# A change to a kernel

A Trainium2 kernel in raw Bass. Each change is traced through the code before it is run; then its result is given, and at the end why.

## The inputs

The reference program's inputs, by name, type and shape:

~~~text
x: float32 [8, 64, 128, 128]
L0_conv_ds_w3: float32 [4, 64, 64, 3, 3]
L0_conv_ds_b3: float32 [4, 64]
L0_conv_ds_w1: float32 [4, 64, 64]
L0_conv_ds_b1: float32 [4, 64]
L0_conv_kg_w1: float32 [8, 16]
L0_conv_kg_b1: float32 [8]
L0_conv_kg_w2: float32 [144, 8]
L0_conv_kg_b2: float32 [144]
L0_conv_lk_filter: float32 [16, 16, 13, 13]
L0_conv_fus_w: float32 [64, 64]
L0_conv_fus_b: float32 [64]
L0_conv_fin_w: float32 [64, 64]
L0_conv_fin_b: float32 [64]
L1_conv_w3: float32 [64, 64, 3, 3]
L1_conv_b3: float32 [64]
L1_conv_w5: float32 [64, 64, 5, 5]
L1_conv_b5: float32 [64]
L1_conv_wr: float32 [64, 10, 1, 1]
L1_conv_br: float32 [64]
~~~

## The kernel

This version passes the check below. Parts that the changes do not touch are left out, as marked.

~~~python
from contextlib import ExitStack
import numpy as np
import concourse.bass as bass
from concourse import mybir
F32 = mybir.dt.float32
F32R = mybir.dt.float32r
ALU = mybir.AluOpType
ACT = mybir.ActivationFunctionType
AX = mybir.AxisListType
P = 128
B, C, H, W = 8, 64, 128, 128
ATT = 16
NI = C - ATT
# ... lines 14 to 16 left out
NPAIR = H // 2
NPB, NCB = 7, 4
DYN = [(pb, cb) for pb in (2, 3, 4) for cb in (1, 2)]
ND = len(DYN)
# ... lines 21 to 23 left out
def slot(dr, dc):
    return (dc // 2) * 4 + dr * 2 + dc % 2
def par(r):
    return slice((1 - r) * C, (2 - r) * C)
PIX = [(dr, dc) for dr in range(2) for dc in range(4)]
class Steps:
    def __init__(self, sem, per_image):
        self.sem, self.per, self.n = sem, per_image, 0
# ... lines 32 to 41 left out
def conv_kernel(nc, x, w3t, w1t, w1, b3, b1, kgw1t, kgb1, kgw2, kgb2, lkt, fus, fusb, fint, finb,
# ... lines 43 to 45 left out
    with ExitStack() as ctx:
        def sb(name, shape, dt=F32, stack=ctx):
            return stack.enter_context(nc.sbuf_tensor(name, shape, dt))
        def sem(name, stack=ctx):
            return stack.enter_context(nc.semaphore(name))
        def psum(name, shape):
            return ctx.enter_context(nc.psum_tensor(name, shape, F32))
        ps_main = psum("ps_main", [P, 2, 512])
# ... lines 54 to 58 left out
        lk_h = sb("lk_h", [P, NPB, NCB, P], F32R)
        lk_l = sb("lk_l", [P, NPB, NCB, P], F32R)
        lk_base = sb("lk_base", [P, ND, P])
# ... lines 62 to 64 left out
        gar = sb("gar", [P, C])
# ... lines 66 to 89 left out
        stat = sb("stat", [P, 16, 6])
        passed = sem("passed")
        def alone(eng):
            eng.sem_inc(passed, 1)
        with ExitStack() as st:
            s_ld = sem("s_ld", st)
            s_lks = sem("s_lks", st)
            s_zero = sem("s_zero", st)
            s_hi = sem("s_hi", st)
            s_lo = sem("s_lo", st)
            s_mm = sem("s_mm", st)
            s_cp = sem("s_cp", st)
            lks = sb("lks", [P, 14, 16, ATT], stack=st)
# ... lines 103 to 109 left out
            gti = sb("gti", [NI, 2, C], stack=st)
# ... lines 111 to 119 left out
            l1_z = sem("l1_z", st)
            l1_ld = sem("l1_ld", st)
            steps = Steps(sem("l1_s", st), 200)
# ... lines 123 to 130 left out
            for r in range(2):
                hp = slice(r * C, r * C + C)
# ... lines 133 to 139 left out
            NLD = len(loads)
            pieces = [(pb, dr, dc) for pb in range(NPB) for dr, dc in PIX]
            with nc.Block() as block:
                @block.sync
                def _(sp):
                    with nc.allow_non_contiguous_dma(reason="small weight layouts"):
# ... lines 146 to 150 left out
                        for r in range(2):
                            hp = slice(r * C, r * C + C)
                            sp.dma_start(wrs[hp, :], wr).then_inc(l1_ld, 16)
                            for k, v in enumerate((c3b, c5b, br)):
                                sp.dma_start(bb[hp, k:k + 1], v.rearrange("(c a) -> c a", a=1)).then_inc(l1_ld, 16)
                        for d, s in loads:
                            sp.dma_start(d, s).then_inc(s_ld, 16)
                        sp.wait_ge(s_zero, 1)
                        for dr, dc in PIX:
                            q = slot(dr, dc) * ATT
                            sp.dma_start(lks[q:q + ATT, 1 - dr:14 - dr, 3 - dc:16 - dc, :], lkt).then_inc(s_lks, 16)
                @block.gpsimd
# ... lines 163 to 168 stand in the diff
                    for pb, dr, dc in pieces:
# ... lines 170 to 175 stand in the diff
                    def step(ins):
                        steps.done(ins)
                        steps.wait(dve)
# ... lines 179 to 186 left out
                    for sh in range(3):
                        for sw in range(3):
# ... lines 189 to 198 left out
                            for r, w0, a in ((0, 2, 3), (1, 0, 0)):
                                hp = par(r)
                                if sw == w0:
                                    d = row_w[hp, 2 - sh:5 - sh, :]
                                    step(dve.tensor_tensor(d, d, tmp[hp, a, :, :], ALU.add))
                                    for side, h0, kx in ((0, 2, 2), (1, 0, 0)):
                                        if sh == h0:
                                            step(dve.tensor_scalar(cor_w[hp, side, :], tmp[hp, a, kx, :], -1.0,
                                                                   None, ALU.mult))
                    for blk in range(3):
                        for m in range(2):
                            step(dve.tensor_copy(tile5[:, blk, :, par(m)], c5[:, 2 * blk - m + 1, :, :]))
                            step(dve.tensor_copy(col_w[:, :, blk, par(m)], cls[:, :, 2 * blk - m + 1, :]))
# ... lines 212 to 217 stand in the diff
                    step(dve.scalar_tensor_tensor(out_b[:, :], wrs[:, 0:1], b_5, out_b[:, :], ALU.mult, ALU.add))
                    step(dve.memset(edge_b[:, :], 1.0))
                    for r, w0, pair in ((0, 2, 0), (1, 0, NPAIR - 1)):
                        hp = par(r)
                        step(dve.tensor_reduce(t[hp], wrs[hp, g(0, w0):g(2, w0) + 1:3], AX.X, ALU.add))
                        step(dve.tensor_scalar(edge_b[hp, 0:W], edge_b[hp, 0:W], t[hp], b_3[hp], ALU.mult, ALU.mult))
                    for side, h0 in ((0, 2), (1, 0)):
                        e = edge_b[:, W + side * NPAIR:W + side * NPAIR + NPAIR]
                        step(dve.tensor_reduce(t, wrs[:, g(h0, 0):g(h0, 2) + 1], AX.X, ALU.add))
                        step(dve.tensor_scalar(e, e, t, b_3, ALU.mult, ALU.mult))
                        for r, w0, pair in ((0, 2, 0), (1, 0, NPAIR - 1)):
# ... lines 229 to 248 stand in the diff
                        hp = slice(r * C, r * C + C)
                        dve.tensor_copy(idt[hp, :, r * C:r * C + C],
                                        ps_q[hp, 0, 0:LEVELS * C].rearrange("p (l o) -> p l o", o=C)).then_inc(s_cp, 1)
                    dve.tensor_tensor(bz[:, :], ps_q[:, 1, 0:1], finb_s[:, :], ALU.add).then_inc(s_cp, 1)
                    dve.wait_ge(s_cp, 5)
                    dve.tensor_copy(idt_h[:, :, :], idt[:, :, :]).then_inc(s_cp, 1)
                    dve.wait_ge(s_cp, 6)
                    dve.tensor_tensor(idt_l[:, :, :], idt[:, :, :], idt_h[:, :, :].bitcast(F32),
                                      ALU.subtract).then_inc(s_cp, 1)
                @block.tensor
                def _(pe):
                    pe.wait_ge(s_ld, 16 * NLD)
                    pe.matmul(ps_main[0:NI, 0, 0:P], fus_s[:, ATT:C], fin_s[:, :, :], start=True, stop=True)
                    pe.matmul(ps_main[:, 0, P:P + C], fus_r[:, :, :], fin_s[:, 0, :], start=True,
                              stop=True, skip_group_check=True).then_inc(s_mm, 1)
                    pe.wait_ge(s_cp, 2)
# ... lines 265 to 272 left out
                    mm.then_inc(s_mm, 1)
# ... lines 274 to 332 left out
        def chain_pooled(pe, image, parts, s_sum, s_chain):
            if s_sum is not None:
                s_sum.at(pe, image, s_sum.per)
            k = 0
            for lv, n in parts:
                mm = pe.matmul(ps_chain[0:ATT, k:k + n], w1a[:, lv, :], rsum[:, k:k + n], start=(k == 0),
                               stop=True, skip_group_check=True)
                k += n
            mm.then_inc(s_chain, 1)
        def chain_hidden(pe, image, n, nparts, s_pooled, s_chain):
            pe.wait_ge(s_pooled, nparts * (image + 1))
            alone(pe)
            pe.matmul(ps_chain[0:ATT // 2, 8:8 + n], kg1[:, :], pooled[:, 0:n], start=True, stop=True,
                      skip_group_check=True).then_inc(s_chain, 1)
        def chain_taps(pe, image, n, s_hdn, s_chain):
            pe.wait_ge(s_hdn, image + 1)
            for t in range(9):
                mm = pe.matmul(ps_chain[:, 16 + n * t:16 + n * t + n], kg2[:, t, :], hdn[:, 0:n],
                               start=(t == 0), stop=True, skip_group_check=True)
            mm.then_inc(s_chain, 1)
        def chain_pooled_dve(dve, image, parts, s_pooled, s_chain):
            dve.wait_ge(s_chain, 3 * image + 1)
            k = 0
            for lv, n in parts:
                side = SIDE.get(lv, H)
                dve.tensor_scalar(pooled[:, k:k + n], ps_chain[0:ATT, k:k + n], 1.0 / (side * side),
                                  b1a[0:ATT, lv:lv + 1], ALU.mult, ALU.add).then_inc(s_pooled, 1)
                k += n
# ... lines 361 to 364 left out
        def chain_act(act, image, n, s_chain, s_hdn):
            act.wait_ge(s_chain, 3 * image + 2)
            act.activation(hdn[:, 0:n], ps_chain[0:ATT // 2, 8:8 + n], ACT.Gelu, bias=kb1[:, 0:1]).then_inc(s_hdn, 1)
# ... lines 368 to 375 left out
        w3h = sb("w3h", [P, 3, 9, P], F32R, stack=st1)
        w3l = sb("w3l", [P, 3, 9, P], F32R, stack=st1)
# ... lines 378 to 390 left out
        with ExitStack() as st:
            def s1(name):
                return sem("p1_" + name, st)
# ... lines 394 to 396 left out
            xc = sb("xc", [P, 2, 8, W], stack=st)
            pl1 = sb("pl1", [P, prow[1], S1], stack=st)
            nh = sb("nh1", [P, LEN1], F32R, stack=st)
            nl = sb("nl1", [P, LEN1], F32R, stack=st)
# ... lines 401 to 403 left out
            fh = sb("fh1", [P, N1 + 6, NQ1 + 4], F32R, stack=st)
            fl = sb("fl1", [P, N1 + 6, NQ1 + 4], F32R, stack=st)
            z1 = sb("z1", [P, N1, S1], stack=st)
            lh = sb("lh1", [P, 512], F32R, stack=st)
            ll = sb("ll1", [P, 512], F32R, stack=st)
            rs = sb("rs1", [P, 4], stack=st)
# ... lines 410 to 419 stand in the diff
                a_g = sem("a_g", se)
                with nc.Block() as block:
                    @block.gpsimd
                    def _(pool):
                        for t in (nh, nl):
                            pool.memset(t[:, :].bitcast(F32), 0.0).then_inc(a_p, 1)
                        for t in (rh, rl, fh, fl):
                            pool.memset(t[:, :, :].bitcast(F32), 0.0).then_inc(a_p, 1)
# ... lines 428 to 443 stand in the diff
                        dve.memset(ga_l[:, :].bitcast(F32), 0.0).then_inc(a_b, 1)
                        dve.wait_ge(a_b, 4)
                        n = 0
                        for k in range(3):
# ... lines 448 to 450 left out
                            dve.tensor_tensor(fa_l[:, k, 112:128], w1a[:, k + 1, :],
                                              fa_h[:, k, 112:128].bitcast(F32), ALU.subtract).then_inc(a_b, 1)
                        for s in range(8):
                            o = slice(s * P + C, s * P + P)
                            dve.tensor_scalar(gst[:, :], gar[:, :], slm[:, s:s + 1], None, ALU.mult).then_inc(a_g, 1)
                            dve.wait_ge(a_g, n + 1)
                            dve.tensor_copy(ga_h[:, o], gst[:, :]).then_inc(a_g, 1)
                            dve.wait_ge(a_g, n + 2)
                            dve.tensor_tensor(ga_l[:, o], gst[:, :], ga_h[:, o].bitcast(F32),
                                              ALU.subtract).then_inc(a_g, 1)
# ... lines 461 to 470 stand in the diff
            Q = 2 + 8
            pieces = [(0, 8 + 2 * D1)] + [(8 * k + 2 * D1, 8 * k + 8 + 2 * D1) for k in range(1, NCH)]
            xc_full = [s1("xc_full0"), s1("xc_full1")]
# ... lines 474 to 485 left out
            qful, qfree = s1("qful"), s1("qfree")
            r_h = s1("r_h")
            r_l = s1("r_l")
            f_h = s1("f_h")
            f_z = s1("f_z")
            sums = Steps(s1("sums"), 1)
            pooled_s, chain, hdn_s, ker_s = s1("pooled"), s1("chain"), s1("hdn"), s1("ker")
# ... lines 493 to 502 left out
            with nc.Block() as block:
                @block.sync
                def _(sp):
# ... lines 506 to 508 left out
                    sp.sem_inc(qfree, 2)
                    sp.sem_inc(r_l, 2)
# ... lines 511 to 619 left out
                def _(dve):
# ... lines 621 to 625 left out
                    def prep_rest(i):
# ... lines 627 to 636 left out
                        for hf, r0 in ((0, 0), (1, D1 + N1)):
                            hp = slice(hf * C, hf * C + C)
# ... lines 639 to 697 left out
                def _(pe):
                    def body(i, last):
# ... lines 700 to 723 left out
                        between = {4: lambda: chain_hidden(pe, i, 1, 1, pooled_s, chain),
# ... lines 725 to 750 left out
        with ExitStack() as st:
            def s1(name):
                return sem("pb_" + name, st)
            order = (3, 2)
            NB = {lv: half[lv] // 2 for lv in order}
            NQ = {lv: SIDE[lv] // 4 for lv in order}
            NBQ = {lv: 2 * NB[lv] * NQ[lv] for lv in order}
            LEN = {lv: prow[lv] * plen[lv] + 2 * DIL[lv] for lv in order}
            pl = {lv: sb(f"pl{lv}", [P, G, prow[lv], SIDE[lv]], stack=st) for lv in order}
            nh = {lv: sb(f"nh{lv}", [P, G, LEN[lv]], F32R, stack=st) for lv in order}
            nl = {lv: sb(f"nl{lv}", [P, G, LEN[lv]], F32R, stack=st) for lv in order}
            rh = {lv: sb(f"rh{lv}", [P, G, half[lv], SIDE[lv] + 8], F32R, stack=st) for lv in order}
            rl = {lv: sb(f"rl{lv}", [P, G, half[lv], SIDE[lv] + 8], F32R, stack=st) for lv in order}
            fh = {lv: sb(f"fh{lv}", [P, G, half[lv] + 6, NQ[lv] + 4], F32R, stack=st) for lv in order}
            fl = {lv: sb(f"fl{lv}", [P, G, half[lv] + 6, NQ[lv] + 4], F32R, stack=st) for lv in order}
            z = {lv: sb(f"z{lv}", [P, G, half[lv], SIDE[lv]], stack=st) for lv in order}
            lh = {lv: sb(f"lh{lv}", [P, G, NBQ[lv]], F32R, stack=st) for lv in order}
            ll = {lv: sb(f"ll{lv}", [P, G, NBQ[lv]], F32R, stack=st) for lv in order}
# ... lines 769 to 773 left out
            items = [(lv, j) for lv in order for j in range(G)]
            NI1 = len(items)
            convs = [(3, None, ps_stat[:, 0:G * half[3] * SIDE[3]])] + [(2, j, ps_main[:, j, :]) for j in range(G)]
            relus = [(0, slice(j * 128, j * 128 + 128)) for j in range(G)] + [(1 - j, slice(0, 512)) for j in range(G)]
            rf_used = (0, 0, 0, G)
            Q = 4 + 16
            ps_lk = {3: ps_edge, 2: ps_more}
# ... lines 781 to 786 stand in the diff
            halo = {lv: s1(f"halo{lv}") for lv in order}
            n_h, n_l = s1("n_h"), s1("n_l")
            main = s1("main")
            mfree = s1("mfree")
            r_h = s1("r_h")
            r_l = s1("r_l")
            qful, qfree = s1("qful"), s1("qfree")
            f_h, f_z = s1("f_h"), s1("f_z")
            pooled_s, chain, hdn_s, ker_s = s1("pooled"), s1("chain"), s1("hdn"), s1("ker")
# ... lines 796 to 807 left out
            with nc.Block() as block:
                @block.sync
                def _(sp):
                    sp.sem_inc(mfree, 2 * G)
                    sp.sem_inc(r_l, 2 * G)
                    sp.sem_inc(qfree, 2)
# ... lines 814 to 826 left out
                    def store(g):
                        sp.wait_ge(qfree, 2 + Q * (g + 1))
# ... lines 829 to 833 left out
                    sp.wait_ge(zero, 2)
# ... lines 835 to 841 left out
                def _(pool):
# ... lines 843 to 846 left out
                    def norm(g):
                        for k, lv in enumerate(order):
                            pool.wait_ge(n_h, 2 * g + k + 1)
                            for j in range(G):
                                pool.tensor_tensor(nview(nl, lv)[:, j], pl[lv][:, j, :, :],
                                                   nview(nh, lv)[:, j].bitcast(F32), ALU.subtract).then_inc(n_l, 1)
                    def body(g, last):
                        for k, (lv, j) in enumerate(items):
                            pool.wait_ge(r_h, NI1 * g + k + 1)
                            s, (b, c) = SIDE[lv], relus[k]
                            pool.tensor_tensor(rl[lv][:, j, :, 2:2 + s],
                                               rf[:, b, c].rearrange("p (r c) -> p r c", c=s),
                                               rh[lv][:, j, :, 2:2 + s].bitcast(F32), ALU.subtract).then_inc(r_l, 1)
# ... lines 860 to 863 left out
                        pool.wait_ge(qfree, 2 + Q * g + 4)
                        alone(pool)
                        for lv in order:
                            n, q = half[lv], NQ[lv]
                            for t in (fh[lv], fl[lv]):
                                for j in range(G):
                                    pool.memset(t[0:C, j, 3:3 + n, 1:2].bitcast(F32), 0.0).then_inc(f_z, 1)
                                    pool.memset(t[C:P, j, 3:3 + n, 1 + q:2 + q].bitcast(F32), 0.0).then_inc(f_z, 1)
                        pool.wait_ge(f_z, 8 * G * (g + 1))
                        alone(pool)
                        if not last:
                            norm(g + 1)
                    for lv in order:
                        pool.memset(pl[lv][:, :, :, :], 0.0).then_inc(zero, 1)
# ... lines 878 to 889 stand in the diff
                    body(NG - 1, True)
                @block.scalar
                def _(act):
                    def norm(g):
                        for k, lv in enumerate(order):
                            act.wait_ge(halo[lv], 32 * G * (g + 1))
                            for j in range(G):
                                ins = act.activation(nview(nh, lv)[:, j], pl[lv][:, j, :, :], ACT.Identity)
                            ins.then_inc(n_h, 1)
                    def body(g, last):
                        for k, (lv, j) in enumerate(items):
                            act.wait_ge(main, 3 * g + (1 if lv == 3 else 2 + j))
                            act.wait_ge(r_l, 2 * G + NI1 * g + rf_used[k])
                            b, c = relus[k]
                            src = ps_stat[:, c] if lv == 3 else ps_main[:, j, :]
                            act.activation(rf[:, b, c], src, ACT.Relu, bias=b3p[:, lv:lv + 1],
                                           accum_out=rsum[:, k:k + 1]).then_inc(mfree, 1)
                        for k, lv in enumerate(order):
                            n, q = NB[lv], NQ[lv]
                            for hf in range(2):
                                act.wait_ge(qful, Q * g + 2 * k + hf + 1)
                                p0 = 3 + n * hf
                                ps = ps_q[:, hf, 0:G * n * (q + 2)].rearrange("p (g n q) -> p g n q", g=G, q=q + 2)
                                act.activation(fh[lv][:, :, p0:p0 + n, 1:q + 2], ps[:, :, :, 0:q + 1], ACT.Identity,
                                               bias=b1a[:, lv:lv + 1]).then_inc(f_h, 1)
                            if k == 0:
                                chain_act(act, g, NI1, chain, hdn_s)
                        if not last:
                            norm(g + 1)
                        for k, lv in enumerate(order):
# ... lines 920 to 926 stand in the diff
                    body(NG - 1, True)
                @block.vector
                def _(dve):
                    def norm(g):
# ... lines 931 to 935 left out
                        for k, lv in enumerate(order):
                            for j in range(G):
                                dst = pl[lv][:, j, DIL[lv]:DIL[lv] + half[lv], :]
                                src = dst if lv == 3 else p2[:, bass.ds(G * g + j, 1), :, :].rearrange(
# ... lines 940 to 942 left out
                    def body(g, last):
# ... lines 944 to 949 left out
                        for k, lv in enumerate(order):
                            n, q = NB[lv], NQ[lv]
                            for hf in range(2):
# ... lines 953 to 960 left out
                                ins.then_inc(qfree, 1)
# ... lines 962 to 972 left out
                        for k, lv in enumerate(order):
                            dve.wait_ge(l_h, 2 * g + k + 1)
                            o = ll[lv][:, :, :].rearrange("p g n -> p (g n)")
                            dve.tensor_tensor(o, ps_lk[lv][:, 0:G * NBQ[lv]],
                                              lh[lv][:, :, :].rearrange("p g n -> p (g n)").bitcast(F32),
                                              ALU.subtract).then_inc(l_l, 1)
                        dve.wait_ge(zst, 16 + 32 * G * g)
                        for k, lv in enumerate(order):
                            n, q = NB[lv], NQ[lv]
                            for p, (dr, dc) in enumerate(PIX):
                                u = 8 * k + p
                                dve.wait_ge(qful, Q * g + 4 + u + 1)
                                src = ps_q[:, p % 2, 0:G * n * q].rearrange("p (g n q) -> p g n q", g=G, q=q)
                                for j in range(G):
                                    dst = z[lv][:, j, dr::2, dc::4]
                                    if lv == 3:
                                        ins = dve.tensor_copy(dst, src[:, j])
                                    else:
                                        ins = dve.tensor_tensor(dst, src[:, j], z[3][:, j, :, dc // 2::2], ALU.add)
                                ins.then_inc(qfree, 1)
                            dve.wait_ge(qfree, 2 + Q * g + 4 + 8 * (k + 1))
                    for k, lv in enumerate(order):
# ... lines 995 to 1000 stand in the diff
                        body(g, False)
                    body(NG - 1, True)
                @block.tensor
                def _(pe):
                    def large(g, k):
                        lv = order[k]
# ... lines 1007 to 1009 left out
                        still = [(pb, cb) for pb in range(NPB) for cb in range(NCB) if (pb, cb) not in DYN]
                        for m, (pb, cb) in enumerate(still):
                            v = (slice(None), slice(None), slice(pb, pb + n), slice(cb, cb + q))
# ... lines 1013 to 1026 left out
                    def body(g, last):
# ... lines 1028 to 1040 left out
                        pe.wait_ge(r_l, 2 * G + NI1 * (g + 1))
                        pe.wait_ge(mfree, 2 * G + NI1 * (g + 1))
                        chain_pooled(pe, g, ((3, G), (2, G)), None, chain)
                        for k, lv in enumerate(order):
                            pe.wait_ge(qfree, Q * g + 2 * k + 2)
# ... lines 1046 to 1082 left out
        NW = NPAIR // 4
        with ExitStack() as st:
# ... lines 1085 to 1093 left out
            x1 = sb("x1", [P, NPAIR + 2, W], stack=st)
            fh = sb("fh0", [P, NPAIR + 6, 36], F32R, stack=st)
            fl = sb("fl0", [P, NPAIR + 6, 36], F32R, stack=st)
# ... lines 1097 to 1106 left out
            with ExitStack() as se:
# ... lines 1108 to 1114 left out
                with nc.Block() as block:
# ... lines 1116 to 1126 left out
                    def _(sp):
                        with nc.allow_non_contiguous_dma(reason="small weight layouts"):
                            sp.wait_ge(b_z, 1)
                            for r in range(2):
                                hp = slice(r * C, r * C + C)
# ... lines 1132 to 1137 left out
                    def _(dve):
# ... lines 1139 to 1147 left out
                        for dr, dc in PIX:
                            hp, q = par(dr), slot(dr, dc) * ATT
# ... lines 1150 to 1173 left out
            MAIN, Q = 36, 40
            QY = 3 * NW // 2
# ... lines 1176 to 1185 left out
            main, mfree, qful, qfree = s2("main"), s2("mfree"), s2("qful"), s2("qfree")
            r_h, r_l, x_z, f_h, f_z = s2("r_h"), s2("r_l"), s2("x_z"), s2("f_h"), s2("f_z")
            sums = Steps(s2("sums"), 1)
            pooled_s, chain, hdn_s, ker_s = s2("pooled"), s2("chain"), s2("hdn"), s2("ker")
            dyn = Steps(s2("dyn"), DSTEPS)
            l_h, bn = s2("l_h"), s2("bn")
# ... lines 1192 to 1197 left out
            def windows(eng, first, body, before={}):
                for w in range(first, 2):
                    body(w, w % 2, w // 2)
                with eng.Fori(1, NW // 2 - 1) as t:
                    for h in range(2):
                        body(2 * t + h, h, t)
                for w in range(NW - 2, NW):
                    if w in before:
                        before[w]()
                    body(w, w % 2, w // 2)
# ... lines 1208 to 1211 left out
            with nc.Block() as block:
                @block.sync
                def _(sp):
                    sp.sem_inc(mfree, 2)
                    sp.sem_inc(qfree, 3)
# ... lines 1217 to 1224 left out
                    def load(i):
                        sp.wait_ge(x_z, NW * (i + 1))
# ... lines 1227 to 1229 left out
                        with sp.Fori(0, NLOAD) as u:
                            sp.wait_ge(o_done, NW * i + 2 * u + 2)
# ... lines 1232 to 1241 left out
                def _(pool):
                    def stage_a(i, w, h, t):
                        pool.wait_ge(x_n, NW * i + w + (2 if is_last(w, 1) else 3))
                        v = x1[:, bass.ds(4 * w + 1, 4), :].rearrange("p a (b c) -> p (a b) c", c=2)
                        zz = zall[:, bass.ds(4 * w, 4), :].rearrange("p a b -> p (a b)").unsqueeze(2)
                        alone(pool)
                        pool.tensor_tensor(v, v, zz.to_broadcast([P, 256, 2]), ALU.add).then_inc(x_z, 1)
                        pool.wait_ge(r_h, NW * i + w + 1)
# ... lines 1250 to 1255 stand in the diff
                                           ALU.subtract).then_inc(y_l, 1)
                    def z_sum(i):
                        pool.wait_ge(z_full, 64 * (i + 1))
                        zz = z23[:, :, :].unsqueeze(3).to_broadcast([P, H // 4, W // 4, 2])
                        for r in range(2):
                            v = zall[:, r::2, :].rearrange("p a (b c) -> p a b c", c=2)
                            alone(pool)
                            pool.tensor_tensor(v, v, zz, ALU.add).then_inc(z_done, 1)
# ... lines 1264 to 1276 stand in the diff
                    z_sum(0)
                    with pool.Fori(0, B - 1) as i:
                        body(i, False)
                    body(B - 1, True)
                @block.scalar
                def _(act):
                    def x_high(i, w, h):
                        act.wait_ge(x_n, NW * i + w + 2)
                        if not is_first(w, 2):
                            act.wait_ge(main, MAIN * i + w - 1)
                        act.activation(xh[:, h, :, 1:1 + W], xnf[:, :, :], ACT.Identity).then_inc(x_h, 1)
                    def f_high(i, t):
                        act.wait_ge(qful, Q * i + 3 * t + 1)
# ... lines 1290 to 1292 left out
                    def stage_a(i, w, h, t):
                        act.wait_ge(main, MAIN * i + w + 1)
                        act.wait_ge(r_l, NW * i + w + 1)
                        act.activation(rf[:, :], ps_main[:, h, :], ACT.Relu, bias=b3p[:, 0:1],
                                       accum_out=rs[:, bass.ds(w, 1)]).then_inc(mfree, 1)
                        if not is_last(w, 2):
                            x_high(i, w + 2, h)
                        if h == 0 and not is_first(w, 1):
                            f_high(i, t - 1)
                    def y_high(i, v, h):
                        act.wait_ge(y_n, NW * i + v + 1)
                        if not is_first(v, 2):
                            act.wait_ge(main, MAIN * i + MC + v - 1)
                        act.activation(yh[:, h, :, 2:2 + W], xn1[:, :, :], ACT.Identity).then_inc(y_h, 1)
                    def store(i, v, h):
                        act.wait_ge(o_done, NW * i + v + 1)
# ... lines 1309 to 1311 left out
                    def stage_c(i, v, h):
                        if not is_last(v, 2):
                            y_high(i, v + 2, h)
# ... lines 1315 to 1322 stand in the diff
                                act.wait_ge(qful, Q * i + QY + 4 * (c - 1))
                            act.activation(lh[:, c % 2, :], ps_main[:, c % 2, :], ACT.Identity).then_inc(l_h, 1)
                        group_stats_act(act, stats, i, root)
                        for v in range(2):
                            y_high(i, v, v)
                        windows(act, 0, lambda v, h, t: stage_c(i, v, h), {} if last else {
                            NW - 2: lambda: x_high(i + 1, 0, 0), NW - 1: lambda: x_high(i + 1, 1, 1)})
# ... lines 1330 to 1334 left out
                    for h in range(2):
                        act.wait_ge(stored[h], 16 + 32 * B * NW // 2)
                @block.vector
                def _(dve):
                    def x_norm(i, w):
                        if is_first(w, 2):
                            dve.wait_ge(m_row, i + 1)
                        dve.wait_ge(x_l, NW * i + w + 1)
# ... lines 1343 to 1346 left out
                    def x_low(i, w, h):
                        dve.wait_ge(x_h, NW * i + w + 1)
                        dve.tensor_tensor(xl[:, h, :, 1:1 + W], xnf[:, :, :], xh[:, h, :, 1:1 + W].bitcast(F32),
                                          ALU.subtract).then_inc(x_l, 1)
# ... lines 1351 to 1361 left out
                    def a_out(i, t):
                        dve.wait_ge(f_h, NW // 2 * i + t + 1)
                        ps = ps_pw[0][:, 0:272].rearrange("p (n q) -> p n q", q=34)
                        dve.scalar_tensor_tensor(fl[:, bass.ds(8 * t + 3, 8), 1:34], ps[:, :, 0:33], b1a[:, 0:1],
                                                 fh[:, bass.ds(8 * t + 3, 8), 1:34].bitcast(F32), ALU.add,
                                                 ALU.subtract).then_inc(qfree, 1)
                        for h in range(2):
                            dve.wait_ge(qful, Q * i + 3 * t + h + 2)
                            dve.wait_ge(x_z, NW * i + 2 * t + h + 1)
                            v = x1[:, bass.ds(8 * t + 4 * h + 1, 4), :].rearrange("p a b -> p (a b)")
                            dve.scalar_tensor_tensor(v, ps_pw[1 + h][:, :], bz[:, 0:1], v, ALU.add,
                                                     ALU.add).then_inc(qfree, 1)
                    def stage_a(i, w, h, t):
                        if not is_last(w, 1):
                            x_low(i, w + 1, 1 - h)
                        if is_first(w, 1):
                            dve.wait_ge(x_full, 16 + 32 * NLOAD * i)
                        if not is_last(w, 2):
                            x_norm(i, w + 2)
                        dve.wait_ge(mfree, 2 + MAIN * i + w + 1)
                        if h == 0 and not is_first(w, 1):
                            dve.wait_ge(qful, Q * i + 3 * t)
                        dve.tensor_copy(rh[:, 4 * h:4 * h + 4, 2:2 + W],
                                        rf[:, :].rearrange("p (a b) -> p a b", b=W)).then_inc(r_h, 1)
                        if h == 0 and not is_first(w, 1):
                            a_out(i, t - 1)
                    def low_lk(i, c):
                        dve.wait_ge(l_h, 4 * i + c + 1)
                        dve.tensor_tensor(ll[:, c % 2, :], ps_main[:, c % 2, :], lh[:, c % 2, :].bitcast(F32),
                                          ALU.subtract).then_inc(mfree, 1)
                    def add_attention(i, c):
                        for dc in range(4):
                            dve.wait_ge(qful, Q * i + QY + 4 * c + dc + 1)
# ... lines 1395 to 1405 stand in the diff
                                          ALU.subtract, ALU.mult).then_inc(y_n, 1)
                    def stage_c(i, v, h):
                        dve.wait_ge(main, MAIN * i + MC + v + 1)
                        dve.wait_ge(stored[h], 16 + 32 * (8 * i + v // 2))
                        o = ot[:, h, :, :]
                        dve.scalar_tensor_tensor(o.rearrange("p a b -> p (a b)"), ps_main[:, h, :], out_b[:, 0:1],
                                                 x1[:, bass.ds(4 * v + 1, 4), :].rearrange("p a b -> p (a b)"),
                                                 ALU.add, ALU.add).then_inc(mfree, 1)
                        dve.wait_ge(mfree, 2 + MAIN * i + MC + v + 1)
                        for first, r, pair in ((True, 0, 0), (False, 1, 3)):
                            if (is_first(v, 1) if first else is_last(v, 1)):
                                hp = par(r)
                                dve.tensor_tensor(o[hp, pair, :], o[hp, pair, :], edge[hp, 0:W],
                                                  ALU.subtract).then_inc(o_row, 1)
                                dve.wait_ge(o_row, 2 * i + r + 1)
                        e = edge[:, W:].rearrange("p (s n) -> p n s", s=2)[:, bass.ds(4 * v, 4), :]
                        dve.tensor_tensor(o[:, :, 0:W:W - 1], o[:, :, 0:W:W - 1], e, ALU.subtract).then_inc(o_done, 1)
                        if not is_last(v, 2):
                            y_norm(i, v + 2)
                    def body(i, last):
# ... lines 1426 to 1433 stand in the diff
                        dynamic_tiles(dve, dyn, kerr[:, 0, :], lk_mid(lk_h), lk_mid(lk_l))
                        dve.wait_ge(qfree, 3 + Q * i + QY)
                        low_lk(i, 0)
# ... lines 1437 to 1443 left out
                        dve.wait_ge(bn, 16 * (i + 1))
                        alone(dve)
# ... lines 1446 to 1455 left out
                        for r, pair in ((0, 1), (1, NPAIR)):
                            hp = par(r)
# ... lines 1458 to 1477 left out
                def _(pe):
# ... lines 1479 to 1488 left out
                    def pointwise(i, t):
                        pe.wait_ge(r_l, NW * i + 2 * t + 3)
                        pe.wait_ge(qfree, Q * i + 3 * t + 1)
                        for dc in range(4):
                            v = (slice(None), slice(None), slice(dc, dc + 133, 4))
                            mm = product(pe, ps_pw[0][:, 0:272].rearrange("p (n q) -> p n q", q=34), fa_h[:, dc, :],
                                         fa_l[:, dc, :], rh[v], rl[v], dc == 0, dc == 3)
                        mm.then_inc(qful, 1)
                        for h in range(2):
                            pe.wait_ge(qfree, Q * i + 3 * t + 2 + h)
                            v = (slice(None), slice(4 * h, 4 * h + 4), slice(2, 2 + W))
                            product(pe, ps_pw[1 + h][:, :].rearrange("p (a b) -> p a b", b=W), idt_h[:, 0, :],
                                    idt_l[:, 0, :], rh[v], rl[v], True, True).then_inc(qful, 1)
                    def stage_a(i, w, h, t):
                        conv3(i, w, h)
                        if h == 0:
                            pointwise(i, t - 1)
                    def attention(i, c):
                        pe.wait_ge(mfree, 2 + MAIN * i + MB + c + 1)
                        for dc in range(4):
                            pe.wait_ge(qfree, Q * i + QY + 4 * c + dc + 2)
                            product(pe, ps_q[:, dc % 2, :], ga_h[:, dc, :], ga_l[:, dc, :], lh[:, c % 2, :],
                                    ll[:, c % 2, :], True, True).then_inc(qful, 1)
                    def conv5(i, v, h):
                        pe.wait_ge(y_l, NW * i + v + 2)
# ... lines 1514 to 1521 left out
                    def border(i):
# ... lines 1523 to 1525 left out
                        for kx in range(5):
                            for r in range(2):
                                hp = slice(r * C, r * C + C)
                                pe.matmul(ps_edge[hp, 0:W], row_w[hp, kx, :], rowf[hp, kx:kx + W], start=(kx == 0),
                                          stop=(kx == 4), skip_group_check=True)
                        for side in range(2):
                            c0 = W + side * NPAIR
                            for blk in range(3):
                                pe.matmul(ps_edge[:, c0:c0 + NPAIR], col_w[:, side, blk, :],
                                          colf[:, side, blk:blk + NPAIR], start=False, stop=False,
                                          skip_group_check=True)
                            for r, pair in ((0, 0), (1, NPAIR - 1)):
                                hp = par(r)
                                mm = pe.matmul(ps_edge[hp, c0 + pair:c0 + pair + 1], cor_w[hp, side, :],
                                               colf[hp, side, pair + 1:pair + 2], start=False, stop=True,
                                               skip_group_check=True)
                        mm.then_inc(e_mm, 1)
                    def layer1(i, v, h):
                        conv5(i, v, h)
                        if is_first(v, 1):
# ... lines 1546 to 1564 stand in the diff
                        group_var_pe(pe, stats, i, avg)
                        windows(pe, 0, lambda v, h, t: layer1(i, v, h))
                        if not last:
# ... lines 1568 to 1576 left out
    for dr, dc in PIX:
# ... lines 1578 to 1580 left out
        for t, (pb, cb) in enumerate(DYN):
# ... lines 1582 to 1621 left out
~~~

## The check

Each version is built for the chip and then run in the instruction-level simulator with its race detector on. The run must end, and the outputs must be finite and agree with the reference within bounds. A version can fail by a data race, a semaphore race, a deadlock, NaN or inf, wrong values, a read of memory that it has not written, or a refusal by the build. The simulator fills memory that was never written with NaN and refuses most reads of bytes that still belong to an earlier tile.

## Change 1, to the kernel above

~~~diff
--- before.py
+++ after.py
@@ -163,6 +163,13 @@
                 def _(pool):
                     pool.memset(lks[:, :, :, :], 0.0).then_inc(s_zero, 1)
                     pool.memset(idt[:, :, :], 0.0).then_inc(s_zero, 1)
+                    pool.wait_ge(s_lks, 16 * 8)
+                    for k, (pb, dr, dc) in enumerate(pieces):
+                        src = lks[:, 2 * pb - dr + 1, 3 - dc:16 - dc:4, :]
+                        q = slot(dr, dc) * ATT
+                        pool.wait_ge(s_hi, k + 1)
+                        pool.tensor_tensor(lk_l[:, pb, :, q:q + ATT], src, lk_h[:, pb, :, q:q + ATT].bitcast(F32),
+                                           ALU.subtract).then_inc(s_lo, 1)
                 @block.scalar
                 def _(act):
                     act.wait_ge(s_lks, 16 * 8)
@@ -170,6 +177,11 @@
                         src = lks[:, 2 * pb - dr + 1, 3 - dc:16 - dc:4, :]
                         q = slot(dr, dc) * ATT
                         act.activation(lk_h[:, pb, :, q:q + ATT], src, ACT.Identity).then_inc(s_hi, 1)
+                    for pb, dr, dc in pieces:
+                        if pb in (2, 3, 4):
+                            q, t = slot(dr, dc) * ATT, (pb - 2) * 2
+                            act.activation(lk_base[:, t:t + 2, q:q + ATT], lks[:, 2 * pb - dr + 1, 3 - dc:16 - dc:4, :]
+                                           [:, 1:3, :], ACT.Identity).then_inc(s_lo, 1)
                 @block.vector
                 def _(dve):
                     steps.start(0)
@@ -212,6 +224,10 @@
                     step(dve.tensor_copy(c5_h[:, :, :, :], tile5[:, :, :, :]))
                     step(dve.tensor_tensor(c5_l[:, :, :, :], tile5[:, :, :, :], c5_h[:, :, :, :].bitcast(F32),
                                            ALU.subtract))
+                    dve.wait_ge(s_ld, 16 * NLD)
+                    dve.wait_ge(s_mm, 1)
+                    dve.tensor_copy(gti[:, :, :], ps_main[0:NI, 0, 0:P]).then_inc(s_cp, 1)
+                    dve.tensor_copy(gar[:, :], ps_main[:, 0, P:P + C]).then_inc(s_cp, 1)
                     b_3, b_5, b_r, t = (bb[:, k:k + 1] for k in range(4))
                     step(dve.tensor_reduce(t, wrs[:, 1:10], AX.X, ALU.add))
                     step(dve.scalar_tensor_tensor(out_b[:, :], t, b_3, b_r, ALU.mult, ALU.add))
@@ -229,20 +245,6 @@
                             hp, k = par(r), g(h0, w0)
                             step(dve.tensor_scalar(t[hp], wrs[hp, k:k + 1], b_3[hp], None, ALU.mult))
                             step(dve.tensor_tensor(e[hp, pair:pair + 1], e[hp, pair:pair + 1], t[hp], ALU.subtract))
-                    dve.wait_ge(s_ld, 16 * NLD)
-                    dve.wait_ge(s_lks, 16 * 8)
-                    for k, (pb, dr, dc) in enumerate(pieces):
-                        src = lks[:, 2 * pb - dr + 1, 3 - dc:16 - dc:4, :]
-                        q = slot(dr, dc) * ATT
-                        dve.wait_ge(s_hi, k + 1)
-                        dve.tensor_tensor(lk_l[:, pb, :, q:q + ATT], src, lk_h[:, pb, :, q:q + ATT].bitcast(F32),
-                                          ALU.subtract).then_inc(s_lo, 1)
-                        if pb in (2, 3, 4):
-                            t = (pb - 2) * 2
-                            dve.tensor_copy(lk_base[:, t:t + 2, q:q + ATT], src[:, 1:3, :]).then_inc(s_lo, 1)
-                    dve.wait_ge(s_mm, 1)
-                    dve.tensor_copy(gti[:, :, :], ps_main[0:NI, 0, 0:P]).then_inc(s_cp, 1)
-                    dve.tensor_copy(gar[:, :], ps_main[:, 0, P:P + C]).then_inc(s_cp, 1)
                     dve.wait_ge(s_mm, 2)
                     dve.wait_ge(s_zero, 2)
                     for r in range(2):
@@ -410,10 +412,11 @@
             coef = sb("coef1", [P, 2], stack=st)
             zeros = sb("zeros1", [P, D1 * S1], stack=st)
             with ExitStack() as se:
-                stage = xc[:, :, :, :].rearrange("p a b c -> p (a b c)")[:, 0:9 * P].rearrange("p (t m) -> p t m", m=P)
+                stage = [b[:, 0:9 * P].rearrange("p (t m) -> p t m", m=P) for b in
+                         (xc[:, :, :, :].rearrange("p a b c -> p (a b c)"), z1[:, :, :].rearrange("p a b -> p (a b)"))]
                 gst = sb("gst", [P, C], stack=se)
                 a_z = sem("a_z", se)
-                a_ld = sem("a_ld", se)
+                a_ld = [sem("a_ld0", se), sem("a_ld1", se)]
                 a_s = sem("a_s", se)
                 a_p = sem("a_p", se)
                 a_b = sem("a_b", se)
@@ -428,16 +431,17 @@
                         pool.memset(zeros[:, :], 0.0).then_inc(a_p, 1)
                     @block.sync
                     def _(sp):
-                        sp.wait_ge(a_z, 1)
+                        sp.wait_ge(a_z, 2)
                         for k in range(3):
-                            if k > 0:
-                                sp.wait_ge(a_s, 2 * k)
+                            if k > 1:
+                                sp.wait_ge(a_s, 2 * (k - 1))
                             for r in range(2):
                                 hp = slice(r * C, r * C + C)
-                                sp.dma_start(stage[hp, :, hp], w3t[k + 1]).then_inc(a_ld, 16)
+                                sp.dma_start(stage[k % 2][hp, :, hp], w3t[k + 1]).then_inc(a_ld[k % 2], 16)
                     @block.vector
                     def _(dve):
-                        dve.memset(stage[:, :, :], 0.0).then_inc(a_z, 1)
+                        for t in stage:
+                            dve.memset(t, 0.0).then_inc(a_z, 1)
                         dve.memset(fa_h[:, :, :].bitcast(F32), 0.0).then_inc(a_b, 1)
                         dve.memset(fa_l[:, :, :].bitcast(F32), 0.0).then_inc(a_b, 1)
                         dve.memset(ga_h[:, :].bitcast(F32), 0.0).then_inc(a_b, 1)
@@ -461,10 +465,10 @@
                             n += 3
                             dve.wait_ge(a_g, n)
                         for k in range(3):
-                            dve.wait_ge(a_ld, 32 * (k + 1))
-                            dve.tensor_copy(w3h[:, k, :, :], stage[:, :, :]).then_inc(a_s, 1)
+                            dve.wait_ge(a_ld[k % 2], 32 * (k // 2 + 1))
+                            dve.tensor_copy(w3h[:, k, :, :], stage[k % 2]).then_inc(a_s, 1)
                             dve.wait_ge(a_s, 2 * k + 1)
-                            dve.tensor_tensor(w3l[:, k, :, :], stage[:, :, :], w3h[:, k, :, :].bitcast(F32),
+                            dve.tensor_tensor(w3l[:, k, :, :], stage[k % 2], w3h[:, k, :, :].bitcast(F32),
                                               ALU.subtract).then_inc(a_s, 1)
             NX = 8
             NCH = S1 // 16
@@ -781,6 +785,7 @@
             cf_s = s1("cf")
             p_acc = s1("p_acc")
             zero = s1("zero")
+            nzero = s1("nzero")
             cg_s = s1("cg_s")
             s3 = s1("s3")
             n_i = s1("n_i")
@@ -878,12 +883,9 @@
                     pool.wait_ge(zero, 2)
                     sums3(0)
                     for lv in order:
-                        for t in (nh[lv], nl[lv]):
-                            pool.memset(t[:, :, :].bitcast(F32), 0.0).then_inc(zero, 1)
-                    for lv in order:
                         for t in (rh[lv], rl[lv], fh[lv], fl[lv]):
                             pool.memset(t[:, :, :, :].bitcast(F32), 0.0).then_inc(zero, 1)
-                    pool.wait_ge(zero, 14)
+                    pool.wait_ge(zero, 10)
                     norm(0)
                     with pool.Fori(0, NG - 1) as g:
                         body(g, False)
@@ -920,7 +922,7 @@
                             act.wait_ge(lk_f, 2 * g + k + 1)
                             act.activation(lh[lv][:, :, :].rearrange("p g n -> p (g n)"),
                                            ps_lk[lv][:, 0:G * NBQ[lv]], ACT.Identity).then_inc(l_h, 1)
-                    act.wait_ge(zero, 14)
+                    act.wait_ge(nzero, 4)
                     norm(0)
                     with act.Fori(0, NG - 1) as g:
                         body(g, False)
@@ -995,6 +997,9 @@
                         k2 = float((H // SIDE[lv]) ** 2)
                         dve.tensor_scalar(coefs[:, k, 0, :], gn0[:, :, 0], k2, None, ALU.mult).then_inc(cf_s, 1)
                         dve.tensor_scalar(coefs[:, k, 1, :], gn0[:, :, 1], 1.0 / k2, None, ALU.mult).then_inc(cf_s, 1)
+                    for lv in order:
+                        for t in (nh[lv], nl[lv]):
+                            dve.memset(t[:, :, :].bitcast(F32), 0.0).then_inc(nzero, 1)
                     dve.wait_ge(cf_s, 4)
                     norm(0)
                     with dve.Fori(0, NG - 1) as g:
@@ -1250,6 +1255,17 @@
                         pool.tensor_tensor(rl[:, 4 * h:4 * h + 4, 2:2 + W], rf[:, :].rearrange("p (a b) -> p a b", b=W),
                                            rh[:, 4 * h:4 * h + 4, 2:2 + W].bitcast(F32),
                                            ALU.subtract).then_inc(r_l, 1)
+                    def outside(i, part):
+                        pool.wait_ge(r_l, NW * i + NW + part)
+                        alone(pool)
+                        pool.wait_ge(qfree, 3 + Q * i + (12 if part == 0 else QY))
+                        alone(pool)
+                        r = slice(3, 35) if part == 0 else slice(35, 3 + NPAIR)
+                        for t in (fh, fl):
+                            pool.memset(t[0:C, r, 1:2].bitcast(F32), 0.0).then_inc(f_z, 1)
+                            pool.memset(t[C:P, r, 33:34].bitcast(F32), 0.0).then_inc(f_z, 1)
+                        pool.wait_ge(f_z, 8 * i + 4 * (part + 1))
+                        alone(pool)
                     def y_low(i, v, h):
                         pool.wait_ge(y_h, NW * i + v + 1)
                         pool.tensor_tensor(yl[:, h, :, 2:2 + W], xn1[:, :, :], yh[:, h, :, 2:2 + W].bitcast(F32),
@@ -1264,13 +1280,8 @@
                     def body(i, last):
                         pool.wait_ge(z_done, 2 * (i + 1))
                         alone(pool)
-                        windows(pool, 0, lambda w, h, t: stage_a(i, w, h, t))
-                        pool.wait_ge(qfree, 3 + Q * i + QY)
-                        alone(pool)
-                        for t in (fh, fl):
-                            pool.memset(t[0:C, 3:3 + NPAIR, 1:2].bitcast(F32), 0.0).then_inc(f_z, 1)
-                            pool.memset(t[C:P, 3:3 + NPAIR, 33:34].bitcast(F32), 0.0).then_inc(f_z, 1)
-                        pool.wait_ge(f_z, 4 * (i + 1))
+                        windows(pool, 0, lambda w, h, t: stage_a(i, w, h, t), {NW - 1: lambda: outside(i, 0)})
+                        outside(i, 1)
                         if not last:
                             z_sum(i + 1)
                         windows(pool, 0, lambda v, h, t: y_low(i, v, h))
@@ -1315,8 +1326,8 @@
                         store(i, v, h)
                     def body(i, last):
                         windows(act, 0, lambda w, h, t: stage_a(i, w, h, t))
+                        chain_act(act, i, 1, chain, hdn_s)
                         f_high(i, NW // 2 - 1)
-                        chain_act(act, i, 1, chain, hdn_s)
                         for c in range(4):
                             act.wait_ge(main, MAIN * i + MB + c + 1)
                             if c >= 2:
@@ -1395,11 +1406,8 @@
                             v = x1[:, 1 + 16 * c:17 + 16 * c, dc::4]
                             dve.tensor_tensor(v, v, ps_q[:, dc % 2, :].rearrange("p (n q) -> p n q", q=32),
                                               ALU.add).then_inc(qfree, 1)
-                        dve.wait_ge(qfree, 3 + Q * i + QY + 4 * c + 4)
-                        for k in range(4):
-                            dve.bn_stats(stat[:, 4 * c + k, :],
-                                         x1[:, 1 + 16 * c + 4 * k:5 + 16 * c + 4 * k, :].rearrange("p a b -> p (a b)")
-                                         ).then_inc(bn, 1)
+                            dve.wait_ge(qfree, 3 + Q * i + QY + 4 * c + dc + 1)
+                            dve.bn_stats(stat[:, 4 * c + dc, :], v).then_inc(bn, 1)
                     def y_norm(i, v):
                         dve.wait_ge(y_l, NW * i + v + 1)
                         dve.tensor_scalar(xn1[:, :, :], x1[:, bass.ds(4 * v, 6), :], m1[:, 0:1], m1[:, 1:2],
@@ -1426,8 +1434,8 @@
                         windows(dve, 0, lambda w, h, t: stage_a(i, w, h, t))
                         sums.start(i)
                         sums.done(dve.tensor_reduce(rsum[:, 0:1], rs[:, :], AX.X, ALU.add))
+                        chain_pooled_dve(dve, i, ((0, 1),), pooled_s, chain)
                         a_out(i, NW // 2 - 1)
-                        chain_pooled_dve(dve, i, ((0, 1),), pooled_s, chain)
                         chain_taps_dve(dve, i, 1, chain, ker_s)
                         dve.wait_ge(ker_s, i + 1)
                         dyn.start(i)
@@ -1546,19 +1554,21 @@
                             border(i)
                     def body(i, last):
                         windows(pe, 1, lambda w, h, t: stage_a(i, w, h, t))
-                        chain_pooled(pe, i, ((0, 1),), sums, chain)
-                        pointwise(i, NW // 2 - 1)
-                        pe.wait_ge(f_z, 4 * (i + 1))
+                        pe.wait_ge(f_z, 8 * i + 4)
                         for c in range(4):
                             between = {}
                             if c == 0:
-                                between = {4: lambda: chain_hidden(pe, i, 1, 1, pooled_s, chain),
-                                           9: lambda: chain_taps(pe, i, 1, hdn_s, chain),
+                                between = {3: lambda: chain_pooled(pe, i, ((0, 1),), sums, chain),
+                                           6: lambda: chain_hidden(pe, i, 1, 1, pooled_s, chain),
+                                           8: lambda: pointwise(i, NW // 2 - 1),
+                                           12: lambda: chain_taps(pe, i, 1, hdn_s, chain),
                                            NSTAT: lambda: dyn.at(pe, i, DSTEPS)}
                             pe.wait_ge(mfree, MAIN * i + MB + c + 1)
                             large_filter(pe, ps_main[:, c % 2, :].rearrange("p (n q) -> p n q", q=32), fh, fl,
                                          16 * c, 16, 32, between).then_inc(main, 1)
-                            if c > 0:
+                            if c == 0:
+                                pe.wait_ge(f_z, 8 * (i + 1))
+                            else:
                                 attention(i, c - 1)
                         attention(i, 3)
                         group_mean_pe(pe, stats, i, avg)
~~~

### Trace

1. Hunks in order.
 - Setup pool: gains the `lk_l` subtraction (reads `lks`, `lk_h`; increments `s_lo`).
 - Setup act: gains the `lk_base` copies.
 - Setup dve: the `gti`/`gar` copies move earlier and the old loop goes.
 - Level 1: `stage` becomes a pair (`xc`, `z1`), `a_ld` a pair, with new `a_z`/`a_s` values.
 - Levels 3 and 2: the `nh`/`nl` memsets move from pool to dve on the new `nzero`; `zero` drops from 14 to 10.
 - Level 0 pool: `outside(i, part)` in two halves on `f_z`.
 - Level 0 act, dve, pe: `chain_act`, `chain_pooled_dve`, `chain_pooled` and `pointwise(7)` move; `bn_stats` goes per `dc`.

2. Setup pool. `pool.wait_ge(s_lks, 16 * 8)` covers all eight DMAs into `lks`, and these follow the memset through `s_zero`. There are 7*8 = 56 pieces. Trip k waits `s_hi` at k+1, which act raises once per piece in the same order; the last value is 56. Both inputs and the output are in SBUF, so GpSimd may take them. An F32R output with an F32 bitcast input has the same form as `y_low`. Closed by `pool.wait_ge(s_hi, k + 1)`.

3. Setup act. `lks[:, idx, 3-dc:16-dc:4, :]` has 4 columns and `[:, 1:3, :]` takes 2, matching `lk_base[:, t:t + 2, ...]`, with t = 0, 2, 4 inside ND = 6. Act already waited for `s_lks`. Can `s_lo`, now raised by two engines, upset a wait? No printed line waits on it. Its total stays 56 + 24 = 80; lines 274 to 332 are left out.

4. Setup dve. The copies read PSUM bank 0 after `s_mm` reaches 1, attached to PE's second matmul, and the Trainium skill's PSUM page has matmuls complete in program order. PE next stops at `pe.wait_ge(s_cp, 2)`, so it does not write during the reads. Could the earlier wait on `s_ld` close a cycle? SP issues `loads` before `sp.wait_ge(s_zero, 1)`, and PE waits only for `s_ld`; no dve step behind dve's wait feeds either. The `s_cp` counts remain 2, then two idt copies and `bz` to 5. The old loop overwrote `t` with an integer; nothing printed after it uses that.

5. Level 1 staging. SP waits `a_z` 2, both memsets. k=0 fills buffer 0 (`a_ld[0]` 32). k=1 fills buffer 1 (`a_ld[1]` 32). k=2 first waits `a_s` >= 2, meaning the copy and subtract of k=0 both finished. Then `a_ld[0]` rises to 64, and dve waits 32*(2//2+1) = 64. Each wait needs both DMAs of its fill, and no third one is in flight on that semaphore. Does anyone else write `z1` in this block? Pool's printed memsets are `nh, nl, rh, rl, fh, fl, zeros`. The slice is 1152 elements; N1*S1 must reach that, and S1 is defined in lines left out. With the 64-wide level that `prow[1]` and `NCH = S1 // 16` suggest, 32*64 = 2048 fits.

6. Levels 3 and 2. The `nh`/`nl` memsets give `nzero` 4 and act waits 4 before writing `nh`. Pool writes `nl` after `n_h`, raised by act after that wait, so the dve memset of `nl` is ordered too. Pool's count is 2 for `pl` plus 8 = 10, matching.

7. Act no longer waits for the zeroing of `rh, rl, fh, fl`. Can act write `fh` before pool's memset has ended? Act's write waits `qful`, from PE after `pe.wait_ge(r_l, 2 * G + NI1 * (g + 1))`. The seed is 2G, so that value needs pool's own `r_l` increments, which follow `pool.wait_ge(zero, 10)`. For `rh`, dve follows act's relu, that follows `main`, and the conv consumes `nl`, written by pool after the wait for 10. The conv's wait on `n_l` and dve's wait before `rh` are in left-out lines, but the diff leaves those lines alone.

8. Level 0 `outside(i, 0)`. NW = 16, Q = 40, QY = 24. Act's wait `r_l >= NW*i + w + 1` at w=0 requires a seed of 1. Before w=15 pool has done 15 windows, so `r_l` is 16i+16, exactly the wait; for part 1 it is 16i+17 after w=15. `qfree` 3+40i+12 means `a_out` 0..3 ended, rows 3..34, and `slice(3, 35)` is those rows. Each `a_out` waits `f_h`, so `fh` is complete there as well. Act's t=4 writes start at row 35, disjoint. Does the wait close a cycle? `a_out(3)` runs in dve's w=8, needing `pointwise(3)` with `r_l` 16i+9 and `x_z` up to 16i+8, all earlier on pool. It does not.

9. PE at c=0 now starts on `f_z` 8i+4. Large-filter rows run from 16c+pb over 16, so c=0 reads rows 0..21, inside the finished half and the border. Part 1 touches rows 35..66, and the late `a_out(7)` touches 59..66. c=1 reads 16..37 and comes after `pe.wait_ge(f_z, 8 * (i + 1))`. The `f_z` totals are 4 per half, 8 per image, and pool waits on them itself.

10. PSUM at c=0. MAIN = 36 gives MB = 16 and MC = 20 from 16+4+16. `mfree` 36i+17 with seed 2 means windows 0..14 were read, so bank 0 is free; window 15 is in bank 1. c=1 waits 36i+18, window 15 included. `chain_pooled` with start goes to `ps_chain`, where `chain_hidden` was already interleaved. `pointwise` goes to `ps_pw`, whose definition is left out, but it already ran between conv windows in `ps_main`.

11. Deadlock walk for c=0.
 - Tile 3 waits `sums`, from dve after all 16 windows.
 - dve's `chain_pooled_dve` sees `chain` 3i+1 and raises `pooled_s`; tile 6 goes.
 - Act's `chain_act` sees 3i+2, then act enters `f_high(7)`.
 - Tile 8 is `pointwise(7)`: `r_l` 16i+17 comes from pool's w=15, and `qfree` 40i+22 through 24 is met by `a_out(6)` reaching 3+21.
 - Act and dve finish `f_high(7)` and `a_out(7)`.
 - Tile 12 uses `hdn_s`, raised before `f_high(7)`; dve then reaches `chain_taps_dve` and the dynamic tiles, which the NSTAT entry awaits.
 - Pool's part 1 needs `qfree` 40i+27, met by `a_out(7)`, and then frees PE for c=1.
 Every wait is fed by an earlier item of another queue. With dve held at `chain` 3i+1, PE at tile 3 needs nothing more from dve.

12. `rh` overwrite: image i+1 at w=0 comes after dve passed `a_out(7)` and thus all `qful` of `pointwise(7)`. That closes the late read.

13. `bn_stats`. v is `[P, 16, 32]`, 512 elements, the same size as before. The four `dc` slices cover each x1 element once; counts are equal, so the aggregate mean and variance agree up to rounding. `bn` stays 16 per image. The wait 3+40i+24+4c+dc+1 is the count after this very add, closing read-after-write. The next `dc` writes other columns. The input now has two free dims; for such a `bn_stats` operand the Trainium skill does not say anything, and 32 steps of 4 equal one row of 128, so it is also a single uniform stride.

14. Weighing. No certain fault was met. The riskiest new access is PE's c=0 read of `fh`/`fl` while the upper half is still being written; it closes on `pe.wait_ge(f_z, 8 * i + 4)` with rows 0..21 against 35 and up. The remaining doubts are the two-dim `bn_stats` operand and unseen waits. The forecast is a pass.

Verdict before the run: it passes the check (chance of passing: 77 in 100).

### Result

The version passed the check.

## Why change 1 passed

A near version failed with a data race:

~~~text
RaceCondition: Serialization hazard (Pool instruction with Q7 core 4 writing SBUF partitions 64-79 then Pool instruction with Q7 core 0 writing SBUF partitions 64-79): the earlier instruction is Pool instruction #542 and engine Pool is only synchronized with Pool instructions through #540 when the current instruction issues; two Q7 cores both reading, or both writing, the same 16 SBUF partitions at the same time can corrupt data and hang the Pool engine (seen on trn2 hardware). Make the Pool engine wait for the earlier instruction's completion before it issues the current one.
Earlier instruction:
[cut]
~~~

From that version to this one:

~~~diff
--- before.py
+++ after.py
@@ -1257,4 +1257,6 @@
                                            ALU.subtract).then_inc(r_l, 1)
                     def outside(i, part):
+                        pool.wait_ge(r_l, NW * i + NW + part)
+                        alone(pool)
                         pool.wait_ge(qfree, 3 + Q * i + (12 if part == 0 else QY))
                         alone(pool)
@@ -1263,4 +1265,6 @@
                             pool.memset(t[0:C, r, 1:2].bitcast(F32), 0.0).then_inc(f_z, 1)
                             pool.memset(t[C:P, r, 33:34].bitcast(F32), 0.0).then_inc(f_z, 1)
+                        pool.wait_ge(f_z, 8 * i + 4 * (part + 1))
+                        alone(pool)
                     def y_low(i, v, h):
                         pool.wait_ge(y_h, NW * i + v + 1)
@@ -1279,5 +1283,4 @@
                         windows(pool, 0, lambda w, h, t: stage_a(i, w, h, t), {NW - 1: lambda: outside(i, 0)})
                         outside(i, 1)
-                        pool.wait_ge(f_z, 8 * (i + 1))
                         if not last:
                             z_sum(i + 1)
~~~

The easiest place to break is `outside(i, 0)`, now run between windows 14 and 15 of Pool. `stage_a` writes all 128 partitions, so partitions 64-79 belong to its core 4. In `t[C:P, r, 33:34]` the operand starts at partition 64, so core 0 writes them. The deciding rule comes from the message: Pool must wait for the earlier instruction's completion.

The near version waited only for `qfree` at 3 + 40i + 12. That covers `a_out(3)`, hence `pointwise(3)` and `r_l` 16i + 9. It says nothing of window 14. The message, core 4 then core 0 with #542 outstanding, likely pairs window 14's `rl` subtraction with a `t[C:P]` memset. `pool.wait_ge(r_l, NW * i + NW + part)` now requires 16i + 16, which includes that subtraction if `r_l` starts at 1 (seed line left out).

The reverse order, memset then window 15, is held by the new `f_z` wait at 8i + 4; the near version lacked it there, and its removal alone was not run.

Before the change, the memsets came after all windows and waited `qfree` 3 + 40i + 24. That needs `a_out(7)`, so `pointwise(7)` and `r_l` 16i + 17: the last subtraction was already complete.

On a chip. No chip run of this version is shown, and a pass in the simulator leaves that open.

The trace in hindsight. The forecast was right, but its reasons missed the nearest risk. Step 8 counted `r_l` 16i+16 as "exactly the wait" and step 9 noted that pool waits on `f_z` itself; neither asked which Q7 cores write partitions 64-79, so the purpose of both waits went unstated. Step 14 ranked PE's first read of `fh`/`fl` as riskiest instead.

Step 5 rested on a guess for S1, step 7 on unseen conv and dve waits, step 8 on an unseen seed of `r_l`, step 9 on the unseen body of `large_filter`, step 10 on the unseen `ps_pw`. The pass settles, for the check, the build's acceptance of the strided `bn_stats` operand and the `stage` slice of `z1`.

To carry over. A wait on another engine protects only as far as the Pool increment it transitively needs.
